# A change to a kernel

A Trainium2 kernel in Tile for eight cores. Each change is traced through the code before it is run; then its result is given, and at the end why.

## The inputs

From the reference program:

~~~python
kernel_name = 'mk_prb_d1_jaxref_r8_76b629'
~~~

The reference program's inputs, by name, type and shape, before any split over the cores:

~~~text
L0_attn_x: bfloat16 [16, 256, 128]
L0_attn_Wq: bfloat16 [128, 128]
L0_attn_bq: bfloat16 [128]
L0_attn_Wk: bfloat16 [128, 128]
L0_attn_bk: bfloat16 [128]
L0_attn_Wv: bfloat16 [128, 128]
L0_attn_bv: bfloat16 [128]
L0_attn_Wo: bfloat16 [128, 128]
L0_attn_bo: bfloat16 [128]
L0_attn_rel_emb: bfloat16 [32, 16]
L0_ffn_router_weight: bfloat16 [8, 128]
L0_ffn_router_bias: bfloat16 [8]
L0_ffn_gate_up_proj: bfloat16 [8, 512, 128]
L0_ffn_gate_up_proj_bias: bfloat16 [8, 512]
L0_ffn_down_proj: bfloat16 [8, 128, 256]
L0_ffn_down_proj_bias: bfloat16 [8, 128]
~~~

## The kernel

This version passes the check below.

~~~python
import math
from contextlib import ExitStack
import ml_dtypes
import numpy as np
import concourse.bass as bass
from concourse import mybir
from concourse.dve_ops import TENSOR_ADD_SAT
from concourse.libnrt import (
    TRN2_NUM_CORES_PER_NODE,
    PhysicalAddress,
    get_dma_mask_from_physical,
    logical_to_physical_core_id,
)
ACT = mybir.ActivationFunctionType
ALU = mybir.AluOpType
AX = mybir.AxisListType
F32 = mybir.dt.float32
BF = mybir.dt.bfloat16
H, HD, D, N, T = 16, 8, 128, 256, 512
E, I = 8, 256
SCALE = HD ** -0.5
ALPHA, LIMIT = 1.702, 7.0
SILU_CAP = ALPHA * LIMIT / (1.0 + math.exp(-ALPHA * LIMIT))
NEG = -1e30
EPS = 1e-5
LIFT = 75.0
SUM_MIN, SUM_MAX, BIAS_MAX = 1e-28, 1e36, 8.0
GOOD = 2 * (128 * 4 * H + 32 * H)
PLAIN = 8
ON_POOL = (7, 10, 13)
ONE_HEAD = {1: (0, 1), 3: (2, 3), 4: (4, 5), 6: (6,), 7: (7,)}
NCORES = 8
NODE = TRN2_NUM_CORES_PER_NODE
def input_shard_spec():
    return {"L0_attn_x": (("core_a", "core_b", "hbm"), None, None)}
def _one_hot():
    n = np.arange(N)
    large = 16 + (
        np.log(np.maximum(n, 1).astype(np.float32) / 16) / math.log(128 / 16) * 16
    ).astype(np.int32)
    bucket = np.where(n < 16, n, np.minimum(large, 31))
    table = np.zeros((32, 384), np.float32)
    table[bucket, 255 - n] = 1.0
    return table.astype(ml_dtypes.bfloat16)
def _constants():
    c = np.zeros((128, 780), np.float32)
    c[:, 0:128] = np.eye(128)
    c[:, 128:256] = np.eye(128)[:, ::-1]
    for r in range(128):
        h = r // 8
        c[r, 256 + 128 * (h // 8) + 64 + h % 8] = -1.0
    for r in range(64):
        c[r, 512 + r // 8] = 1.0
    for i in range(8):
        c[64 + i, 512 + i] = 1.0
        c[64 + i, 522:524] = 1.0
    for h in range(16):
        c[h, 524 + 128 * (h // 8) + 64 + h % 8] = 1.0
    return c.astype(ml_dtypes.bfloat16)
def _arms(arm):
    rank = arm.logical % NCORES
    base = arm.logical - rank
    phys = [
        logical_to_physical_core_id(base + r, arm.node_id_4, trn_type="TRN2")
        for r in range(NCORES)
    ]
    masks = [0] + [get_dma_mask_from_physical(phys[r], phys[0]) for r in range(1, NCORES)]
    return rank, phys, masks
def kernel(tc, ins, outs):
    nc = tc.nc
    pe, act, dve, pool = (
        mybir.EngineType.PE, mybir.EngineType.Activation, mybir.EngineType.DVE, mybir.EngineType.Pool,
    )
    x = ins["L0_attn_x"]
    xf = x[:, :, :].flatten_outer_dims()
    out = outs[0]
    gu = ins["L0_ffn_gate_up_proj"][:, :, :].flatten_outer_dims()
    dn = ins["L0_ffn_down_proj"][:, :, :].flatten_outer_dims()
    const_d = nc.inline_tensor(_constants(), name="constants")
    onehot_d = nc.inline_tensor(_one_hot(), name="rel_onehot")
    tz = nc.dram_tensor("rel_rows", [H, 384], BF)
    cd = nc.dram_tensor("combine_rows", [E, T], BF)
    def row(ap):
        return ap[:].rearrange("(o d) -> o d", o=1)
    with (
        tc.sbuf_pool(name="sb", bufs=1) as sb,
        tc.sbuf_pool(name="work", bufs=3) as wk,
        tc.psum_pool(name="psF", bufs=2) as psF,
        tc.psum_pool(name="psO", bufs=1) as psO,
        tc.psum_pool(name="psY", bufs=1) as psY,
        ExitStack() as late,
        tc.manual_schedule(engines={pe, act, dve, pool}),
    ):
        st = sb.tile([64, 128], BF, name="st")
        nc.vector.memset(st[:], 0.0)
        eps = sb.tile([128, 1], F32, name="eps")
        nc.vector.memset(eps[:], EPS)
        xt = sb.tile([128, 4, 128], BF, name="xt")
        nc.sync.dma_start(out=xt[:], in_=xf.rearrange("(p t) d -> p t d", t=4))
        rel = sb.tile([32, H], BF, name="rel")
        nc.gpsimd.dma_start(out=rel[:], in_=ins["L0_attn_rel_emb"][:, :])
        oneh = sb.tile([32, 384], BF, name="oneh")
        nc.scalar.dma_start(out=oneh[:], in_=onehot_d[:, :])
        con = sb.tile([128, 780], BF, name="con")
        nc.sync.dma_start(out=con[:], in_=const_d[:, :])
        wst = sb.tile([128, 4, 128], BF, name="wst")
        nc.sync.dma_start(out=wst[:, 0, :], in_=ins["L0_attn_Wq"][:, :])
        nc.sync.dma_start(out=wst[:, 1, :], in_=ins["L0_attn_Wk"][:, :])
        nc.sync.dma_start(out=st[41:42, :], in_=row(ins["L0_attn_bq"]))
        nc.sync.dma_start(out=st[42:43, :], in_=row(ins["L0_attn_bk"]))
        warm = sb.tile([128, 1], F32, name="warm")
        nc.scalar.activation(warm[:], eps[:], ACT.Sqrt)
        nc.gpsimd.dma_start(
            out=st[0:32, :],
            in_=ins["L0_ffn_gate_up_proj_bias"][:, :].rearrange("e (t p) -> (e t) p", p=128),
        )
        nc.gpsimd.dma_start(out=st[32:40, :], in_=ins["L0_ffn_router_weight"][:, :])
        nc.gpsimd.dma_start(out=st[40:41, :], in_=row(ins["L0_attn_bv"]))
        rb = sb.tile([128, E], BF, name="rb")
        nc.gpsimd.dma_start(out=rb[:], in_=row(ins["L0_ffn_router_bias"]).broadcast_to([128, E]))
        nc.gpsimd.dma_start(out=wst[:, 2, :], in_=ins["L0_attn_Wv"][:, :])
        nc.gpsimd.dma_start(out=wst[:, 3, :], in_=ins["L0_attn_Wo"][:, :])
        ident = con[:, 0:128]
        ones = sb.tile([1, 128], BF, name="ones")
        nc.vector.memset(ones[:], 1.0)
        zero = sb.tile([128, 1], BF, name="zero")
        nc.vector.memset(zero[:], 0.0)
        wp = sb.tile([128, 2, 2, 128], BF, name="wp")
        nc.vector.memset(wp[:], 0.0)
        va = sb.tile([128, 4, H, HD + 1], BF, name="va")
        nc.vector.memset(va[:, :, :, HD], 1.0)
        tsb = sb.tile([H, 384], BF, name="tsb")
        nc.vector.memset(tsb[:, 256:384], NEG)
        qT = sb.tile([128, 2, T], BF, name="qT")
        nc.vector.memset(qT[64:128], 0.0)
        pt = psF.tile([H, 384], F32, name="pt", tag="F")
        nc.tensor.matmul(pt[:], lhsT=rel[:], rhs=oneh[:], start=True, stop=True)
        nc.scalar.activation(tsb[:, 0:256], pt[:, 0:256], ACT.Copy, scale=SCALE)
        nc.sync.dma_start(out=tz[:, :], in_=tsb[:])
        guT = sb.tile([128, E * 2 * I], BF, name="guT")
        def load_gate_up(i):
            nc.sync.dma_start_transpose(
                out=guT[:, i * 1024:(i + 1) * 1024], in_=gu[i * 1024:(i + 1) * 1024, :]
            )
        load_gate_up(0)
        bt = sb.tile([128, H, 256], BF, name="bt")
        for h0, h1 in ((0, 2), (2, 8), (8, 16)):
            src = bass.AP(tensor=tz, offset=384 * h0, ap=[[1, 128], [384, h1 - h0], [1, 256]])
            nc.sync.dma_start(out=bt[:, h0:h1, :], in_=src)
        for i in range(1, 4):
            load_gate_up(i)
        db = sb.tile([E, 128], BF, name="db")
        nc.gpsimd.dma_start(out=db[:], in_=ins["L0_ffn_down_proj_bias"][:, :])
        bo = sb.tile([1, 128], BF, name="bo")
        nc.gpsimd.dma_start(out=bo[:], in_=row(ins["L0_attn_bo"]))
        every = sb.tile([128, NCORES, 4, 128], BF, name="every")
        nc.gpsimd.memset(every[:], 0.0)
        stats = sb.tile([128, 4, 6], F32, name="stats")
        mv = sb.tile([128, 4, 2], F32, name="mv")
        for t in range(4):
            nc.vector.bn_stats(stats[:, t, :], xt[:, t, :])
        for t in range(4):
            nc.vector.bn_aggr(mv[:, t, :], stats[:, t, :])
        rstd = sb.tile([128, 4], F32, name="rstd")
        nc.scalar.activation(rstd[:], mv[:, :, 1], ACT.Sqrt, bias=eps[:])
        nc.scalar.activation(warm[:], eps[:], ACT.Exp)
        nc.vector.reciprocal(rstd[:], rstd[:])
        xn = sb.tile([128, 4, 128], BF, name="xn")
        for t in range(4):
            nc.vector.tensor_scalar(
                xn[:, t, :], xt[:, t, :], mv[:, t, 0:1], rstd[:, t:t + 1], op0=ALU.subtract, op1=ALU.mult
            )
        wT = sb.tile([128, 4, 128], BF, name="wT")
        early = ExitStack()
        psP = early.enter_context(tc.psum_pool(name="psP", bufs=1))
        pw = psP.tile([128, 4, 128], BF, name="pw")
        pst = psO.tile([128, 2, 64], BF, name="pst", tag="O")
        for w in range(2):
            nc.tensor.transpose(pw[:, w, :], wst[:, w, :], ident)
        nc.vector.tensor_copy(wT[:, 0:2, :], pw[:, 0:2, :])
        nc.vector.tensor_copy(wp[:, :, :, 0:64], pw[:, 0:2, :].rearrange("p w (a c) -> p w a c", a=2))
        xnT = sb.tile([128, T], BF, name="xnT")
        px = psF.tile([128, T], BF, name="px", tag="F")
        for t in range(4):
            nc.tensor.transpose(px[:, t * 128:(t + 1) * 128], xn[:, t, :], ident)
        def tokens(b):
            nc.vector.tensor_copy(
                xnT[:, b * N:(b + 1) * N].rearrange("d (p t) -> d t p", t=4),
                px[:].rearrange("d (t p) -> d t p", t=4)[:, :, 64 * b:64 * b + 64],
            )
        tokens(0)
        nc.tensor.transpose(pst[:, 0, :], st[:], con[0:64, 0:64])
        nc.tensor.transpose(pst[0:64, 1, :], st[:, 64:128], con[0:64, 0:64])
        cols = sb.tile([128, 43], F32, name="cols")
        nc.vector.tensor_copy(cols[:], pst[:, 0, 0:43])
        mask = sb.tile([128, 12], F32, name="mask")
        nc.vector.tensor_copy(mask[:], con[:, 512:524])
        nc.vector.tensor_copy(mask[0:64, 8:12:2], pst[0:64, 0, 41:43])
        nc.vector.tensor_copy(mask[0:64, 9:12:2], pst[0:64, 1, 41:43])
        colb = sb.tile([128, 9], BF, name="colb")
        nc.vector.tensor_copy(colb[:], pst[:, 0, 32:41])
        tokens(1)
        tmx = sb.tile([H, 1], F32, name="tmx")
        nc.vector.tensor_reduce(tmx[:], tsb[:, 0:256], axis=AX.X, op=ALU.max)
        tmb = sb.tile([H, 1], BF, name="tmb")
        nc.vector.tensor_scalar(tmb[:], tmx[:], -1.0, None, op0=ALU.mult)
        qk = sb.tile([128, 2, T], BF, name="qk")
        kT = sb.tile([128, 2, T], BF, name="kT")
        km = sb.tile([128, 8, 2, T], BF, name="km")
        half = [slice(0, N), slice(N, T)]
        def packed(b):
            pqk = psF.tile([128, 2, N], F32, name="pqk", tag="F")
            for w in (1, 0):
                nc.tensor.matmul(pqk[:, w, :], lhsT=wT[:, w, :], rhs=xnT[:, half[b]], start=True, stop=True)
            for w in (1, 0):
                nc.scalar.activation(qk[:, w, half[b]], pqk[:, w, :], ACT.Identity, bias=cols[:, 41 + w:42 + w])
        def project(w, a, dst):
            nc.tensor.matmul(dst, lhsT=wp[:, w, a, :], rhs=xnT[:], start=True, stop=True)
        def project_out(w, a, src):
            r = 64 + 64 * w
            nc.scalar.activation(
                (qT, kT)[w][0:r, a, :], src[0:r], ACT.Identity, bias=mask[0:r, 8 + 2 * w + a:9 + 2 * w + a]
            )
        packed(0)
        pk0 = psP.tile([128, 512], F32, name="pk0")
        pq0 = psP.tile([128, 512], F32, name="pq0")
        project(1, 0, pk0[:])
        project(0, 0, pq0[:])
        project_out(1, 0, pk0[:])
        project_out(0, 0, pq0[:])
        for w in range(2, 4):
            nc.tensor.transpose(pw[:, w, :], wst[:, w, :], ident)
        pr = psF.tile([128, 5, E], F32, name="pr", tag="F")
        for a in range(2):
            nc.tensor.matmul(
                pr[:, 4, a:a + 1], lhsT=con[0:H, 524 + 128 * a:652 + 128 * a], rhs=tmb[:], start=True, stop=True
            )
        for t in range(4):
            nc.tensor.matmul(pr[:, t, :], lhsT=xnT[:, t * 128:(t + 1) * 128], rhs=colb[:, 0:8], start=True, stop=True)
        lg = sb.tile([128, 4, E], F32, name="lg")
        top = sb.tile([128, 4, 8], F32, name="top")
        sel = sb.tile([128, 4, E], F32, name="sel")
        le = sb.tile([128, 4, E], F32, name="le")
        ee = sb.tile([128, 4, E], F32, name="ee")
        es = sb.tile([128, 4], F32, name="es")
        cmb = sb.tile([128, 4, E], BF, name="cmb")
        kx = sb.tile([128, 2, T], BF, name="kx")
        pk = sb.tile([128, 2, T], BF, name="pk")
        top1 = sb.tile([128, T], BF, name="top1")
        def scan(j, b):
            op, init = ((ALU.max, NEG), (ALU.min, -NEG))[j]
            nc.vector.tensor_tensor_scan(
                kx[:, j, half[b]], zero[:].broadcast_to([128, N]), qk[:, 1, half[b]], init, op0=ALU.add, op1=op
            )
        def ends(b):
            c = half[b]
            nc.vector.tensor_tensor(pk[:, :, c], kx[:, :, c], qk[:, 0:1, c].broadcast_to([128, 2, N]), op=ALU.mult)
        def larger(b):
            c = half[b]
            nc.vector.tensor_tensor(top1[:, c], pk[:, 0, c], pk[:, 1, c], op=ALU.max)
        shifts = {}
        def shift_in(b, tiles):
            psh = psF.tile([128, 2, N], F32, name="psh", tag="F")
            for a in tiles:
                nc.tensor.matmul(
                    psh[:, a, :], lhsT=con[:, 256 + 128 * a:384 + 128 * a], rhs=top1[:, half[b]], start=True, stop=True
                )
            shifts[b] = psh
        def shift_out(b, tiles):
            psh = shifts[b]
            for a in tiles:
                nc.scalar.activation(
                    qT[64:72, a, half[b]], psh[64:72, a], ACT.Identity, bias=lb[64:72, a:a + 1]
                )
        def one_head(eng, i, a, b):
            c = half[b]
            if eng is nc.scalar:
                eng.activation(km[:, i, a, c], kT[:, a, c], ACT.Copy, scale=mask[:, i:i + 1])
            elif eng is nc.vector:
                eng.tensor_scalar(km[:, i, a, c], kT[:, a, c], mask[:, i:i + 1], None, op0=ALU.mult)
            else:
                eng.tensor_tensor(km[:, i, a, c], kT[:, a, c], mask[:, i:i + 1].broadcast_to([128, N]), op=ALU.mult)
        scan(0, 0)
        scan(1, 0)
        nc.vector.tensor_copy(wT[:, 2:4, :], pw[:, 2:4, :])
        pk1 = psP.tile([128, 512], F32, name="pk1")
        pq1 = psY.tile([128, 512], F32, name="pq1", tag="Y")
        project(1, 1, pk1[:])
        project(0, 1, pq1[:])
        project_out(1, 1, pk1[:])
        early.close()
        psS = late.enter_context(tc.psum_pool(name="psS", bufs=2, reuse_waits="tile"))
        ss = []
        for i in range(8):
            one_head(nc.gpsimd, i, 1, 0)
        good = sb.tile([128, 160], BF, name="good")
        nc.gpsimd.memset(good[:], 0.0)
        nc.gpsimd.tensor_scalar(good[0:32, 128:144], rel[:], -BIAS_MAX / SCALE, None, op0=ALU.is_ge)
        nc.gpsimd.tensor_scalar(good[0:32, 144:160], rel[:], BIAS_MAX / SCALE, None, op0=ALU.is_le)
        ends(0)
        lb = sb.tile([128, 2], F32, name="lb")
        nc.vector.tensor_scalar(lb[:], pr[:, 4, 0:2], LIFT, None, op0=ALU.add)
        one_head(nc.vector, 0, 0, 0)
        one_head(nc.vector, 1, 0, 0)
        larger(0)
        nc.vector.tensor_tensor(lg[:], pr[:, 0:4, :], rb[:].unsqueeze(1).broadcast_to([128, 4, E]), op=ALU.add)
        one_head(nc.vector, 2, 0, 0)
        for t in range(4):
            nc.vector.max(top[:, t, :], lg[:, t, :])
        eb = sb.tile([128, H, 128], BF, name="eb")
        def bias_factors(step):
            nc.scalar.activation(eb[:, 2 * step:2 * step + 2, :], bt[:, 2 * step:2 * step + 2, 127::-1], ACT.Exp)
        def biases(step, s, plain):
            for j in range(2):
                h = 2 * (step % 8) + j
                diag = bt[:, h:h + 1, 255:127:-1].broadcast_to([128, 2, 128])
                nc.tensor.matmul(
                    s[:, j, 0:256].rearrange("p (c q) -> p c q", c=2), lhsT=ident, rhs=diag,
                    start=plain, stop=not plain,
                )
                if plain:
                    nc.tensor.matmul(s[:, j, 256:384], lhsT=ident, rhs=bt[:, h, 127::-1], start=False, stop=False)
        def products(step, s, plain):
            q0 = step // 8 * N
            for j in range(2):
                h = 2 * (step % 8) + j
                a, i = h // 8, h % 8
                qv = qT[:, a, q0:q0 + N]
                for c in range(2):
                    dst = s[:, j, 0:128] if c == 0 else s[:, j, 256:384]
                    if plain:
                        nc.tensor.matmul(
                            dst, lhsT=km[:, i, a, q0:q0 + 128], rhs=qv[:, c * 128:c * 128 + 128], start=False, stop=False
                        )
                if not plain:
                    nc.tensor.matmul(
                        s[:, j, :].rearrange("p (c q) -> p c q", c=2)[:, :, 0:128], lhsT=km[:, i, a, q0:q0 + 128],
                        rhs=qv.rearrange("p (c q) -> p c q", c=2), start=True, stop=False,
                    )
                nc.tensor.matmul(
                    s[:, j, 128:256], lhsT=km[:, i, a, q0 + 128:q0 + N], rhs=qT[:, a, q0 + 128:q0 + N],
                    start=False, stop=plain,
                )
        def scores(step):
            ss.append(psS.tile([128, 2, 512], F32, name="s", tag="S"))
            for part in (biases, products) if step < PLAIN else (products, biases):
                part(step, ss[step], step < PLAIN)
        ss.append(psS.tile([128, 2, 512], F32, name="s", tag="S"))
        biases(0, ss[0], True)
        shift_in(0, (0,))
        shift_out(0, (0,))
        project_out(0, 1, pq1[:])
        nc.vector.tensor_tensor(le[:], lg[:], top[:, :, 0:1].broadcast_to([128, 4, E]), op=ALU.subtract)
        nc.vector.tensor_tensor(sel[:], lg[:], top[:, :, 3:4].broadcast_to([128, 4, E]), op=ALU.is_ge)
        products(0, ss[0], True)
        shift_in(0, (1,))
        pv = psO.tile([128, 4, 128], F32, name="pv", tag="O")
        for t in range(4):
            nc.tensor.matmul(pv[:, t, :], lhsT=xnT[:, t * 128:(t + 1) * 128], rhs=wT[:, 2, :], start=True, stop=True)
        nc.scalar.activation(ee[:], le[:], ACT.Exp)
        one_head(nc.vector, 3, 0, 0)
        nc.vector.tensor_copy(va[:, :, :, 0:HD], pv[:].rearrange("p t (h e) -> p t h e", h=H))
        nc.vector.tensor_tensor(ee[:], ee[:], sel[:], op=ALU.mult)
        one_head(nc.vector, 4, 0, 0)
        nc.vector.reduce_sum(es[:], ee[:], axis=AX.X)
        one_head(nc.vector, 5, 0, 0)
        nc.vector.reciprocal(es[:], es[:])
        one_head(nc.vector, 6, 0, 0)
        nc.vector.tensor_tensor(cmb[:], ee[:], es[:].unsqueeze(2).broadcast_to([128, 4, E]), op=ALU.mult)
        one_head(nc.vector, 7, 0, 0)
        scores(1)
        for i in range(8):
            one_head(nc.gpsimd, i, 1, 1)
        u1 = sb.tile([128, 16, T], BF, name="u1")
        sg = sb.tile([128, 16, T], BF, name="sg")
        gb = sb.tile([128, 32], F32, name="gb")
        ub = sb.tile([128, 32], F32, name="ub")
        nc.vector.tensor_scalar(ub[:], cols[:, 0:32], 1.0, None, op0=ALU.add)
        nc.vector.tensor_scalar(gb[:], cols[:, 0:32], ALPHA, None, op0=ALU.mult)
        ups = [(e, i) for e in range(E) for i in range(2)]
        def up(step):
            e, i = ups[step]
            pu = psF.tile([128, T], F32, name="pu", tag="F")
            col = e * 2 * I + I + i * 128
            nc.tensor.matmul(pu[:], lhsT=guT[:, col:col + 128], rhs=xnT[:], start=True, stop=True)
            jc = e * 4 + 2 + i
            nc.vector.custom_op(
                TENSOR_ADD_SAT, out=u1[:, step, :], in0=pu[:],
                in1=ub[:, jc:jc + 1].broadcast_to([128, T]), s0=LIMIT + 1.0, s1=1.0 - LIMIT,
            )
            nc.gpsimd.tensor_tensor(u1[:, step, :], u1[:, step, :], cb[:, ups[step][0], :], op=ALU.mult)
        pgs = {}
        def gate_products(pair):
            pg = psS.tile([128, 2, 512], F32, name="pg", tag="S")
            for k in range(2):
                e, i = ups[2 * pair + k]
                col = e * 2 * I + i * 128
                nc.tensor.matmul(pg[:, k, :], lhsT=guT[:, col:col + 128], rhs=xnT[:], start=True, stop=True)
            pgs[pair] = pg
        def gates(pair):
            pg = pgs[pair]
            for k in range(2):
                e, i = ups[2 * pair + k]
                jc = e * 4 + i
                nc.scalar.activation(
                    sg[:, 2 * pair + k, :], pg[:, k, :], ACT.Silu, bias=gb[:, jc:jc + 1], scale=ALPHA
                )
        cS = sb.tile([E, T], BF, name="cS")
        cT = sb.tile([E, T], BF, name="cT")
        cb = sb.tile([128, E, T], BF, name="cb")
        dnT = sb.tile([128, 2, E * 128], BF, name="dnT")
        def transposed(b, on):
            po = psF.tile([128, N], BF, name="po", tag="F")
            for t in range(2):
                nc.tensor.transpose(po[:, t * 128:(t + 1) * 128], on[:, t, :, :].rearrange("p h e -> p (h e)"), ident)
            nc.vector.tensor_copy(oT[:, half[b]], po[:])
        def rows(y):
            nc.tensor.matmul(
                y[:].rearrange("p t d -> p (t d)"), lhsT=ident, rhs=xt[:].rearrange("p t d -> p (t d)"),
                start=True, stop=False,
            )
            for t in range(4):
                nc.tensor.matmul(y[:, t, :], lhsT=cT[:, t:T:4], rhs=db[:], start=False, stop=False)
            for t in range(4):
                nc.tensor.matmul(y[:, t, :], lhsT=ones[:], rhs=brow[:], start=False, stop=False)
        def attended(y):
            for t in range(4):
                nc.tensor.matmul(y[:, t, :], lhsT=oT[:, t:T:4], rhs=wT[:, 3, :], start=False, stop=False)
        def normalised(b, o):
            nc.vector.tensor_scalar(ll[:, b], o[:, :, :, HD], 1e-30, None, op0=ALU.max)
            rl = wk.tile([128, 2, H], F32, name="rl", tag="rl")
            nc.vector.reciprocal(rl[:], ll[:, b])
            on = wk.tile([128, 2, H, HD], BF, name="on", tag="on")
            nc.vector.tensor_tensor(
                on[:], o[:, :, :, 0:HD], rl[:].unsqueeze(3).broadcast_to([128, 2, H, HD]), op=ALU.mult
            )
            return on
        def values(step, p, o):
            b = step // 8
            for j in range(2):
                h = 2 * (step % 8) + j
                v0, v1 = va[:, 2 * b, h, :], va[:, 2 * b + 1, h, :]
                nc.tensor.matmul(o[:, 0, h, :], lhsT=p[:, j, 0:128], rhs=v0, start=True, stop=True)
                nc.tensor.matmul(o[:, 1, h, :], lhsT=p[:, j, 256:384], rhs=v0, start=True, stop=False)
                nc.tensor.matmul(o[:, 1, h, :], lhsT=p[:, j, 128:256], rhs=v1, start=False, stop=True)
        oT = sb.tile([128, T], BF, name="oT")
        ll = sb.tile([128, 2, 2, H], F32, name="ll")
        y = None
        for step in range(16):
            b, hp = step // 8, step % 8
            p = wk.tile([128, 2, 384], BF, name="p", tag="P")
            nc.scalar.activation(p[:], ss[step][:, :, 0:384], ACT.Exp)
            if 6 <= step < 14:
                bias_factors(step - 6)
            if step >= PLAIN:
                nc.vector.tensor_tensor(
                    p[:, :, 256:384], p[:, :, 256:384], eb[:, 2 * hp:2 * hp + 2, :], op=ALU.mult
                )
            if step == 0:
                shift_out(0, (1,))
            if step == 2:
                packed(1)
            if step == 5:
                shift_out(1, (0, 1))
            for i in ONE_HEAD.get(step, ()):
                one_head(nc.scalar, i, 0, 1)
            if hp == 0:
                o = psO.tile([128, 2, H, HD + 1], F32, name="o", tag="O")
            if step == 4:
                shift_in(1, (0, 1))
            if step == 9:
                transposed(0, on)
            if step >= 2:
                up(step - 2)
            if step + 2 < 16:
                scores(step + 2)
            else:
                gate_products(step - 14)
            if step == 15:
                gates(0)
                gates(1)
            values(step, p, o)
            if step == 0:
                pc = psF.tile([E, T], BF, name="pc", tag="F")
                for t in range(4):
                    nc.tensor.transpose(pc[:, t * 128:(t + 1) * 128], cmb[:, t, :], ident)
                nc.vector.tensor_scalar(cS[:], pc[:], 1.0 / ALPHA, None, op0=ALU.mult)
                nc.sync.dma_start(out=cd[:, :], in_=cS[:])
                for j in range(2):
                    nc.sync.dma_start(
                        out=cb[:, 4 * j:4 * j + 4, :],
                        in_=bass.AP(tensor=cd, offset=4 * j * T, ap=[[0, 128], [T, 4], [1, T]]),
                    )
                nc.sync.dma_start_transpose(out=dnT[:], in_=dn)
                nc.vector.tensor_copy(cT[:], pc[:])
            if step == 2:
                scan(0, 1)
                scan(1, 1)
                ends(1)
                larger(1)
            if step == 1:
                pb = psF.tile([1, 128], F32, name="pb", tag="F")
                nc.tensor.matmul(pb[:], lhsT=colb[:, 8:9], rhs=wT[:, 3, :], start=True, stop=True)
                brow = sb.tile([1, 128], BF, name="brow")
                nc.vector.tensor_tensor(brow[:], pb[:], bo[:], op=ALU.add)
            if step == 2:
                y = psY.tile([128, 4, 128], F32, name="y", tag="Y")
                rows(y)
            if hp == 7:
                on = normalised(b, o)
                if b == 1:
                    up(14)
                    up(15)
                    transposed(1, on)
        def cap(step):
            nc.vector.tensor_scalar(sg[:, step, :], sg[:, step, :], SILU_CAP, None, op0=ALU.min)
        def down(step, y, pooled=()):
            e, i = ups[step]
            ac = wk.tile([128, T], BF, name="ac", tag="ac")
            eng = nc.gpsimd if step in pooled else nc.vector
            eng.tensor_tensor(ac[:], sg[:, step, :], u1[:, step, :], op=ALU.mult)
            for t in range(4):
                nc.tensor.matmul(
                    y[:, t, :], lhsT=ac[:, t:T:4], rhs=dnT[:, i, e * 128:(e + 1) * 128],
                    start=False, stop=(step == 15 and t == 3),
                )
        ls = ll[:].rearrange("p b t h -> p (b t h)")
        nc.gpsimd.tensor_scalar(good[:, 0:64], ls, SUM_MIN, None, op0=ALU.is_ge)
        nc.gpsimd.tensor_scalar(good[:, 64:128], ls, SUM_MAX, None, op0=ALU.is_le)
        total = sb.tile([1, 1], F32, name="total")
        bad = sb.tile([1, 1], mybir.dt.int32, name="bad")
        def counted():
            pn = psF.tile([1, 160], F32, name="pn", tag="F")
            nc.tensor.matmul(pn[:], lhsT=va[:, 0, 0, HD:HD + 1], rhs=good[:], start=True, stop=True)
            return pn
        def decided(pn):
            nc.vector.reduce_sum(total[:], pn[:], axis=AX.X)
            nc.vector.tensor_scalar(bad[:], total[:], GOOD - 0.5, None, op0=ALU.is_lt)
        def exact():
            nc.vector.memset(qT[64:72], 0.0)
            top2 = sb.tile([128, 2, 2, 2, 128], BF, name="top2")
            nc.vector.memset(top2[:], 0.0)
            for step in range(16):
                b, h0 = step // 8, 2 * (step % 8)
                a, q0 = h0 // 8, b * N
                s = psS.tile([128, 2, 512], F32, name="s", tag="S")
                for j in range(2):
                    h = h0 + j
                    for c in range(2):
                        nc.tensor.matmul(
                            s[:, j, c * 128:128 + 256 * c], lhsT=con[:, 128:256], rhs=bt[:, h, 128 - 128 * c:256],
                            start=True, stop=False,
                        )
                        nc.tensor.matmul(
                            s[:, j, c * 128:128 + 256 * c], lhsT=qT[:, a, q0 + c * 128:q0 + (c + 1) * 128],
                            rhs=km[:, h % 8, a, q0:q0 + (c + 1) * 128], start=False, stop=True,
                        )
                for c in range(2):
                    nc.vector.tensor_reduce(
                        top2[:, b, a, c, 64 + h0 % 8:66 + h0 % 8], s[:, :, c * 128:128 + 256 * c], axis=AX.X, op=ALU.max
                    )
            for b in range(2):
                for a in range(2):
                    pm = psF.tile([128, N], BF, name="pm", tag="F")
                    for c in range(2):
                        nc.tensor.transpose(pm[:, c * 128:(c + 1) * 128], top2[:, b, a, c, :], ident)
                    nc.scalar.activation(qT[64:72, a, half[b]], pm[64:72], ACT.Copy, scale=-1.0)
            for b in range(2):
                o = psO.tile([128, 2, H, HD + 1], F32, name="o", tag="O")
                for step in range(8 * b, 8 * b + 8):
                    s = psS.tile([128, 2, 512], F32, name="s", tag="S")
                    biases(step, s, True)
                    products(step, s, True)
                    p = wk.tile([128, 2, 384], BF, name="p", tag="P")
                    nc.scalar.activation(p[:], s[:, :, 0:384], ACT.Exp)
                    values(step, p, o)
                on = normalised(b, o)
                po = psF.tile([128, N], BF, name="po", tag="F")
                for t in range(2):
                    nc.tensor.transpose(po[:, t * 128:(t + 1) * 128], on[:, t, :, :].rearrange("p h e -> p (h e)"), ident)
                nc.scalar.copy(oT[:, half[b]], po[:])
            again = psO.tile([128, 4, 128], F32, name="again", tag="O")
            rows(again)
            attended(again)
            for step in range(16):
                down(step, again)
            result(again)
        cap(0)
        attended(y)
        for step in range(16):
            if step % 2 == 0 and step // 2 + 2 < 8:
                gate_products(step // 2 + 2)
                gates(step // 2 + 2)
            if step < 15:
                cap(step + 1)
            down(step, y, ON_POOL)
            if step == 10:
                pn = counted()
            if step == 12:
                decided(pn)
        mine = [sb.tile([128, 2, 128], BF, name=f"mine{k}") for k in range(2)]
        def result(y):
            nc.vector.tensor_copy(mine[0][:], y[:, 0:2])
            nc.scalar.copy(mine[1][:], y[:, 2:4])
        verdict = nc.values_load(bad[0:1, 0:1], engines=[pe, act, dve], min_val=0, max_val=1)
        result(y)
        with tc.If(verdict == 1):
            exact()
        with tc.collective(replica_groups=[list(range(NCORES))], shared_outs=[every[:]], sems=1) as cc:
            (recv,) = cc.sems
            for arm in tc.SwitchCoreId([mybir.EngineType.Pool], n=4 * NODE):
                rank, phys, masks = _arms(arm)
                if rank:
                    to = PhysicalAddress.from_phys(phys[0])
                    for k in range(2):
                        cc.remote_dma(
                            every[:, rank, 2 * k:2 * k + 2], mine[k][:], remote_sem=recv, pid=to.pnc,
                            routing_id=to.rid, dma_engine_mask=masks[rank],
                        )
                else:
                    cc.wait_entry_barrier(synchronizes=[every[:]])
                    cc.wait_inc(recv, 2 * sum(bin(k).count("1") for k in masks), acquire=[every[:]])
        of = out[:, :, :].flatten_outer_dims().rearrange("(r p t) d -> p r t d", p=128, t=4)
        for k in range(2):
            nc.scalar.dma_start(out=of[:, 0, 2 * k:2 * k + 2], in_=mine[k][:])
        nc.sync.dma_start(out=of[:, 1:NCORES], in_=every[:, 1:NCORES])
~~~

## The check

Each version is built for the chip and then run in the instruction-level simulator with its race detector on. The run must end, and the outputs must be finite and agree with the reference within bounds. A version can fail by a data race, a semaphore race, a deadlock, NaN or inf, wrong values, a read of memory that it has not written, or a refusal by the build. The simulator fills memory that was never written with NaN and refuses most reads of bytes that still belong to an earlier tile. Tile gives a tile its slot at its first write; tiles of one tag take their slots in the order in which the code first writes them, while other ready work may be reordered; a deadlock over slots is found when the kernel is built. The race detector takes semaphore waits and drains, with what follows from them, as order. Queue order serves between TensorE's matmuls and transposes, except in the row-tile case below; on another engine it does not order a compute instruction's write after an earlier compute instruction's read, whatever the distance. It also counts as data races, when nothing orders them, two engines on one PSUM bank and 32-partition quadrant, reads included; two matmuls from different row tiles of one tiling mode into one bank and quadrant; and two Pool instructions in which different Q7 cores both read or both write the same 16 partitions, the cores being counted from each operand's start partition. A wait on an engine's compute instruction covers its earlier compute instructions. Most reads of SBUF or PSUM bytes last written under another tensor's name are refused, padding included.

## Change 1, to the kernel above

~~~diff
--- before.py
+++ after.py
@@ -28,7 +28,7 @@
 GOOD = 2 * (128 * 4 * H + 32 * H)
 PLAIN = 8
 ON_POOL = (7, 10, 13)
-ONE_HEAD = {1: (0, 1), 3: (2, 3), 4: (4, 5), 6: (6,), 7: (7,)}
+ONE_HEAD = {1: (0, 1, 2, 3), 5: (4, 5), 6: (6, 7)}
 NCORES = 8
 NODE = TRN2_NUM_CORES_PER_NODE
 def input_shard_spec():
@@ -208,10 +208,14 @@
         kT = sb.tile([128, 2, T], BF, name="kT")
         km = sb.tile([128, 8, 2, T], BF, name="km")
         half = [slice(0, N), slice(N, T)]
-        def packed(b):
+        pqks = {}
+        def packed_products(b):
             pqk = psF.tile([128, 2, N], F32, name="pqk", tag="F")
             for w in (1, 0):
                 nc.tensor.matmul(pqk[:, w, :], lhsT=wT[:, w, :], rhs=xnT[:, half[b]], start=True, stop=True)
+            pqks[b] = pqk
+        def packed_out(b):
+            pqk = pqks[b]
             for w in (1, 0):
                 nc.scalar.activation(qk[:, w, half[b]], pqk[:, w, :], ACT.Identity, bias=cols[:, 41 + w:42 + w])
         def project(w, a, dst):
@@ -221,7 +225,8 @@
             nc.scalar.activation(
                 (qT, kT)[w][0:r, a, :], src[0:r], ACT.Identity, bias=mask[0:r, 8 + 2 * w + a:9 + 2 * w + a]
             )
-        packed(0)
+        packed_products(0)
+        packed_out(0)
         pk0 = psP.tile([128, 512], F32, name="pk0")
         pq0 = psP.tile([128, 512], F32, name="pq0")
         project(1, 0, pk0[:])
@@ -274,9 +279,7 @@
                 )
         def one_head(eng, i, a, b):
             c = half[b]
-            if eng is nc.scalar:
-                eng.activation(km[:, i, a, c], kT[:, a, c], ACT.Copy, scale=mask[:, i:i + 1])
-            elif eng is nc.vector:
+            if eng is nc.vector:
                 eng.tensor_scalar(km[:, i, a, c], kT[:, a, c], mask[:, i:i + 1], None, op0=ALU.mult)
             else:
                 eng.tensor_tensor(km[:, i, a, c], kT[:, a, c], mask[:, i:i + 1].broadcast_to([128, N]), op=ALU.mult)
@@ -354,10 +357,11 @@
         nc.vector.tensor_tensor(sel[:], lg[:], top[:, :, 3:4].broadcast_to([128, 4, E]), op=ALU.is_ge)
         products(0, ss[0], True)
         shift_in(0, (1,))
+        nc.scalar.activation(ee[:], le[:], ACT.Exp)
+        scores(1)
         pv = psO.tile([128, 4, 128], F32, name="pv", tag="O")
         for t in range(4):
             nc.tensor.matmul(pv[:, t, :], lhsT=xnT[:, t * 128:(t + 1) * 128], rhs=wT[:, 2, :], start=True, stop=True)
-        nc.scalar.activation(ee[:], le[:], ACT.Exp)
         one_head(nc.vector, 3, 0, 0)
         nc.vector.tensor_copy(va[:, :, :, 0:HD], pv[:].rearrange("p t (h e) -> p t h e", h=H))
         nc.vector.tensor_tensor(ee[:], ee[:], sel[:], op=ALU.mult)
@@ -368,7 +372,6 @@
         one_head(nc.vector, 6, 0, 0)
         nc.vector.tensor_tensor(cmb[:], ee[:], es[:].unsqueeze(2).broadcast_to([128, 4, E]), op=ALU.mult)
         one_head(nc.vector, 7, 0, 0)
-        scores(1)
         for i in range(8):
             one_head(nc.gpsimd, i, 1, 1)
         u1 = sb.tile([128, 16, T], BF, name="u1")
@@ -409,8 +412,7 @@
         cT = sb.tile([E, T], BF, name="cT")
         cb = sb.tile([128, E, T], BF, name="cb")
         dnT = sb.tile([128, 2, E * 128], BF, name="dnT")
-        def transposed(b, on):
-            po = psF.tile([128, N], BF, name="po", tag="F")
+        def transposed(b, on, po):
             for t in range(2):
                 nc.tensor.transpose(po[:, t * 128:(t + 1) * 128], on[:, t, :, :].rearrange("p h e -> p (h e)"), ident)
             nc.vector.tensor_copy(oT[:, half[b]], po[:])
@@ -458,18 +460,16 @@
                 )
             if step == 0:
                 shift_out(0, (1,))
-            if step == 2:
-                packed(1)
-            if step == 5:
+            if step == 1:
+                packed_out(1)
+            if step == 4:
                 shift_out(1, (0, 1))
-            for i in ONE_HEAD.get(step, ()):
-                one_head(nc.scalar, i, 0, 1)
             if hp == 0:
                 o = psO.tile([128, 2, H, HD + 1], F32, name="o", tag="O")
-            if step == 4:
+            if step == 3:
                 shift_in(1, (0, 1))
             if step == 9:
-                transposed(0, on)
+                transposed(0, on, psF.tile([128, N], BF, name="po", tag="F"))
             if step >= 2:
                 up(step - 2)
             if step + 2 < 16:
@@ -479,6 +479,8 @@
             if step == 15:
                 gates(0)
                 gates(1)
+            if step == 0:
+                packed_products(1)
             values(step, p, o)
             if step == 0:
                 pc = psF.tile([E, T], BF, name="pc", tag="F")
@@ -493,35 +495,40 @@
                     )
                 nc.sync.dma_start_transpose(out=dnT[:], in_=dn)
                 nc.vector.tensor_copy(cT[:], pc[:])
-            if step == 2:
+            if step == 1:
                 scan(0, 1)
                 scan(1, 1)
                 ends(1)
                 larger(1)
-            if step == 1:
                 pb = psF.tile([1, 128], F32, name="pb", tag="F")
                 nc.tensor.matmul(pb[:], lhsT=colb[:, 8:9], rhs=wT[:, 3, :], start=True, stop=True)
                 brow = sb.tile([1, 128], BF, name="brow")
                 nc.vector.tensor_tensor(brow[:], pb[:], bo[:], op=ALU.add)
-            if step == 2:
-                y = psY.tile([128, 4, 128], F32, name="y", tag="Y")
-                rows(y)
+            for i in ONE_HEAD.get(step, ()):
+                one_head(nc.vector, i, 0, 1)
             if hp == 7:
                 on = normalised(b, o)
                 if b == 1:
+                    po = psO.tile([128, N], BF, name="po", tag="O")
                     up(14)
                     up(15)
-                    transposed(1, on)
+                    y = psY.tile([128, 4, 128], F32, name="y", tag="Y")
+                    rows(y)
+                    gate_products(2)
+                    transposed(1, on, po)
+                    gate_products(3)
         def cap(step):
             nc.vector.tensor_scalar(sg[:, step, :], sg[:, step, :], SILU_CAP, None, op0=ALU.min)
-        def down(step, y, pooled=()):
+        acs = {}
+        def weighted(step, eng):
+            ac = wk.tile([128, T], BF, name="ac", tag="ac", bufs=6)
+            eng.tensor_tensor(ac[:], sg[:, step, :], u1[:, step, :], op=ALU.mult)
+            acs[step] = ac
+        def down(step, y):
             e, i = ups[step]
-            ac = wk.tile([128, T], BF, name="ac", tag="ac")
-            eng = nc.gpsimd if step in pooled else nc.vector
-            eng.tensor_tensor(ac[:], sg[:, step, :], u1[:, step, :], op=ALU.mult)
             for t in range(4):
                 nc.tensor.matmul(
-                    y[:, t, :], lhsT=ac[:, t:T:4], rhs=dnT[:, i, e * 128:(e + 1) * 128],
+                    y[:, t, :], lhsT=acs[step][:, t:T:4], rhs=dnT[:, i, e * 128:(e + 1) * 128],
                     start=False, stop=(step == 15 and t == 3),
                 )
         ls = ll[:].rearrange("p b t h -> p (b t h)")
@@ -583,21 +590,28 @@
             rows(again)
             attended(again)
             for step in range(16):
+                weighted(step, nc.vector)
                 down(step, again)
             result(again)
         cap(0)
-        attended(y)
         for step in range(16):
             if step % 2 == 0 and step // 2 + 2 < 8:
-                gate_products(step // 2 + 2)
+                if step >= 4:
+                    gate_products(step // 2 + 2)
                 gates(step // 2 + 2)
             if step < 15:
                 cap(step + 1)
-            down(step, y, ON_POOL)
+            weighted(step, nc.gpsimd if step in ON_POOL else nc.vector)
+            if step == 1:
+                attended(y)
             if step == 10:
                 pn = counted()
             if step == 12:
                 decided(pn)
+            if step >= 2:
+                down(step - 2, y)
+        down(14, y)
+        down(15, y)
         mine = [sb.tile([128, 2, 128], BF, name=f"mine{k}") for k in range(2)]
         def result(y):
             nc.vector.tensor_copy(mine[0][:], y[:, 0:2])
~~~

### Trace

1. Hunks in order.
- `ONE_HEAD` becomes `{1: (0, 1, 2, 3), 5: (4, 5), 6: (6, 7)}`; it indexes `km[:, i, 0, 256:512]`.
- `packed` splits into `packed_products` (PE, a `pqk` of tag "F") and `packed_out` (ACT, into `qk`); call 0 runs both at once.
- `one_head` loses its ACT arm.
- `scores(1)` (tag "S", `km`, `qT`, `bt`) and the Exp into `ee` move ahead of `pv` (tag "O").
- The old `scores(1)` line after `one_head(nc.vector, 7, 0, 0)` goes.
- `transposed` takes `po` as an argument.
- In the loop, `packed_out(1)` moves to step 1, `shift_out(1, ...)` to 4, `shift_in(1, ...)` to 3, and `packed_products(1)` to step 0.
- The scans move to step 1; `one_head` runs on DVE; `y`, `rows`, `gate_products(2)` and `(3)` move to step 15, with the last `po` in tag "O".
- `down` splits into `weighted` (tag "ac", bufs=6) and `down`, which lags by two; `attended(y)` moves to trip 1.
- `exact` calls `weighted` before `down`.

2. `ONE_HEAD` by hand. Heads 0 to 3 of half 1 are written at step 1, 4 and 5 at step 5, 6 and 7 at step 6. The first reader of half 1 is `scores(8)`, called in step 6, with heads 0 and 1. Heads 4 and 5 are read by `scores(10)` in step 8, and 6 and 7 by `scores(11)` in step 9. In every case the write is traced earlier. DVE's `tensor_scalar` takes SBUF inputs `kT` and `mask`, both starting at partition 0, so it is legal.

3. Does the split `packed` keep its slot order in "F", which has two slots? The run is psh(0), psh(1), pqk(1), pc, pb, pu(0). pqk(1) takes the slot of the first psh, whose reader `shift_out(0, (0,))` is earlier on ACT. pc needs the second psh, read by `shift_out(0, (1,))` in step 0 after the first Exp. pb needs pqk(1), read by `packed_out(1)` in step 1 on ACT after Exp(1). pu(0) needs pc, read by DVE for `cS` and `cT`. Each release waits only on earlier work, so no cycle is seen here.

4. The moved `scores(1)`. The call is `for part in (biases, products) if step < PLAIN`, so with step 1 both run with `plain` true. In `products(1, ...)`, q0 = 0, and `h = 2 * (step % 8) + j` gives h = 2 for j = 0 and h = 3 for j = 1; a = 0 and i = 2, 3. The operands are `lhsT=km[:, i, a, q0:q0 + 128]` and `km[:, i, a, q0 + 128:q0 + N]`. So `km[:, 2, 0, 0:256]` and `km[:, 3, 0, 0:256]` are read.
Who writes them before that point? Half 0 with a = 0 is written by `one_head(nc.vector, i, 0, 0)`. The lines for 0 and 1 stand after `lb`, and 2 stands after `lg`. The line `one_head(nc.vector, 3, 0, 0)` stands after the `pv` matmuls, which now follow `scores(1)`.

5. Could something else fill `km[:, 3, 0, 0:256]`? The Pool loop `one_head(nc.gpsimd, i, 1, 0)` writes a = 1 only, and `one_head(nc.gpsimd, i, 1, 1)` writes a = 1 of half 1. No memset covers `km`; the memsets cover `wp`, `va`, `qT`, `every`, `good` and others. The loop's `one_head` covers half 1. So those bytes have no writer ahead of the read.
Could the schedule still put the write first? Dependencies follow the order of the trace: a read traced before a write makes that write wait for the read. PE's matmul therefore runs on unwritten bytes whatever the timing, and the DVE write for head 3 follows it. This is a real fault on every schedule.

6. What the fault would carry on: the products enter `ss[1][:, 1]`, then `p` through Exp and `o[:, :, 3, :]`. NaN would spread there if the read itself were not refused, but the root is the unwritten read.

7. `pv` after `scores(1)`: tag "O" has one slot, last held by `pst`, whose readers (`cols`, `mask`, `colb`) are earlier on DVE. `o` then waits for the `va` copy of `pv`. The Exp into `ee` reads `le`, written earlier. This place closes.

8. Steps 3 and 4 of the loop: `shift_in(1, (0, 1))` in step 3 reads `top1` of half 1, written by `larger(1)` in step 1. That psh is freed by `shift_out` in step 4 on ACT, before up(2)'s pu needs the slot. `qT[64:72, a, 256:512]` is ready in the trace before `scores(8)`. Closed by `if step == 4: shift_out(1, (0, 1))`.

9. Step 15: `gate_products(2)` needs the slot of pg(0), read by `gates(0)`, issued earlier on ACT; `gate_products(3)` likewise needs `gates(1)`. `po` in "O" needs `o`, read by `normalised`. `y` in "Y" follows `pq1`, read by `project_out(0, 1, pq1[:])`. `rows(y)` opens the bank with start=True before `attended(y)`, which opens nothing.

10. Tail: `weighted(k)` is traced two trips before `down(k)`, with six slots against about three alive; `down(14, y)` and `down(15, y)` close the group with stop at step 15. `attended(y)` in trip 1 precedes `down(0, y)` in trip 2. `gates(2)` and `gates(3)` find `pgs` filled in step 15. In `exact`, `acs[step]` is refreshed before each use. The growth is three tiles of 1 KiB per partition.

11. Weighing: steps 2, 3 and 7 to 10 show no deadlock, and no build rule is broken there. Step 5 stands: head 3's masked keys are read before any write. The forecast is a read of never-written memory in the second score step, certain on every schedule; NaN downstream is the second way it might be named.

Verdict before the run: it reads memory that it has not written, or goes out of bounds (chance of passing: 3 in 100).

### Result

The version read memory that it had not written, or went out of bounds.

~~~text
concourse.bass_interp.WorkerFailure: Worker process crashed during simulation: 1 (exit code 1), 2 (exit code 1), 3 (exit code 1), 4 (exit code 1), 5 (exit code 1), 6 (exit code 1), 7 (exit code 1), 8 (exit code 1)
Worker 1 raised RuntimeError: Attempt to read data for sbuf tensor km_221 (id: 39) accessed memory that's uninitialized
(The other workers' errors are in this exception's `raised`, and on stderr.)
~~~

## Trying a fix

Step 5 of the trace found this fault. The read of "sbuf tensor km_221" is `products(1, ...)` taking `km[:, 3, 0, 0:256]` as weights. The moved `scores(1)` now precedes `one_head(nc.vector, 3, 0, 0)`. That write must be traced before the read.

~~~diff
--- before.py
+++ after.py
@@ -359,9 +359,9 @@
         shift_in(0, (1,))
         nc.scalar.activation(ee[:], le[:], ACT.Exp)
+        one_head(nc.vector, 3, 0, 0)
         scores(1)
         pv = psO.tile([128, 4, 128], F32, name="pv", tag="O")
         for t in range(4):
             nc.tensor.matmul(pv[:, t, :], lhsT=xnT[:, t * 128:(t + 1) * 128], rhs=wT[:, 2, :], start=True, stop=True)
-        one_head(nc.vector, 3, 0, 0)
         nc.vector.tensor_copy(va[:, :, :, 0:HD], pv[:].rearrange("p t (h e) -> p t h e", h=H))
         nc.vector.tensor_tensor(ee[:], ee[:], sel[:], op=ALU.mult)
~~~

Head 3 is now written before `scores(1)` and head 2 already was, so both key blocks are ready. DVE's own order is unchanged, since no DVE line stood between the two places, and no tile is added. `kT` and `mask` are written earlier, so no wait cycle arises. The remaining risk is a fault hidden later: the moved slots of tag "F", the step 15 tiles or the delayed `down`. Counted by hand, their releases close. Chance of passing: 88 in 100.

The patched version passed the check.

The run confirms that every byte `scores(1)` reads is now written first, and that no second fault in the moved lines showed in the check; no chip ran it. The patch cures the fault and keeps `scores(1)` ahead of `pv`. PE's `products(1, ...)`, and the `pv` matmuls queued behind it, now wait for head 3's keys. Directly after `one_head(nc.vector, 2, 0, 0)` would be another place for the write.

## Why change 1 failed

The deciding rule comes from the stated check: memory never written may as a rule not be read. Tile derives its waits from the traced order, so a write traced late can only wait behind the read. Before the change, `scores(1)` stood after `one_head(nc.vector, 7, 0, 0)`, so all eight slices `km[:, i, 0, 0:256]` had been written. A chip, not run, would be harmed as well: the matmuls would take whatever SBUF held, spoiling head 3's scores.

The trace in hindsight. The forecast was right. Step 4 decided it by putting head 3's read before its writer, and step 5 excluded every other writer; both hold.

The result settles the doubt in step 6: the read itself was refused.

To carry over. When a block of matmuls is moved earlier, work out every index it reads and find the line that writes each slice before the new position, since Tile orders a later-traced write after the read.
